# A change to a kernel

A Trainium2 kernel in raw Bass. Each change is traced through the code before it is run; then its result is given, and at the end why.

## The inputs

From the reference program:

~~~python
kernel_name = 'mk_metaformer_d1_conv_nhwc256_r4_6f48cd'
~~~

The reference program's inputs, by name, type and shape:

~~~text
x: float32 [2, 128, 16, 64]
L0_conv_t_norm: float32 [6, 64]
L0_conv_t_Win: float32 [6, 64, 296]
L0_conv_t_cw: float32 [6, 4, 160]
L0_conv_t_cb: float32 [6, 160]
L0_conv_t_dtb: float32 [6, 8]
L0_conv_t_Alog: float32 [6, 8]
L0_conv_t_D: float32 [6, 8]
L0_conv_t_gn: float32 [6, 128]
L0_conv_t_Wout: float32 [6, 128, 64]
L0_conv_b_norm: float32 [6, 64]
L0_conv_b_Win: float32 [6, 64, 296]
L0_conv_b_cw: float32 [6, 4, 160]
L0_conv_b_cb: float32 [6, 160]
L0_conv_b_dtb: float32 [6, 8]
L0_conv_b_Alog: float32 [6, 8]
L0_conv_b_D: float32 [6, 8]
L0_conv_b_gn: float32 [6, 128]
L0_conv_b_Wout: float32 [6, 128, 64]
L0_ffn_gate_w: float32 [64, 16]
L0_ffn_gate_b: float32 [16]
L0_ffn_w1: float32 [16, 64, 128]
L0_ffn_w2: float32 [16, 64, 128]
L0_ffn_w3: float32 [16, 128, 64]
~~~

## The kernel

This version passes the check below. Parts that the changes do not touch are left out, as marked.

~~~python
from contextlib import ExitStack
import concourse.bass as bass
from concourse import mybir
ALU = mybir.AluOpType
ACT = mybir.ActivationFunctionType
AX = mybir.AxisListType
F32 = mybir.dt.float32
BF16 = mybir.dt.bfloat16
P = 128
QUAD = 32
HALF = 64
NBATCH = 2
C = 64
T = 128
BANDS = 16
TOK = T * BANDS
NL = 6
NPASS = 2 * NL
NBLOCK = NBATCH * NPASS
NPAIR = 8
DIN = 128
NST = 16
HEADS = 8
HD = DIN // HEADS
DCONV = 4
PADW = DCONV - 1
CONVD = DIN + 2 * NST
PROJ = 2 * DIN + 2 * NST + HEADS
E = 16
# ... lines 30 to 32 left out
CK = 512
NCK = TOK // CK
NJ = NBATCH * HALF // 8
R_TGT = NPART * HEADS
R_HIGH = QUAD
R_SEQ = R_HIGH + NPART * HEADS
R_TOK = HALF
LL, LH, HH = range(3)
BLOCKS = ((LL, LH, HH), (LL, HH))
EM_SLOTS = 4
RING = 4
def pass_of(k):
    return k // NBATCH
def kind(k):
    return pass_of(k) % 2
class Turns:
    def __init__(self):
        self.turn, self.next, self.count = {}, 0, [0] * RING
    def take(self, *key):
        self.turn[key] = (self.next, self.count[self.next])
        self.count[self.next] += 1
        self.next = (self.next + 1) % RING
# ... lines 55 to 58 left out
    def one(self, name, n, c=0):
        if n < NBLOCK:
            self.take(name, n, c)
    def two(self, name, n, c=0):
# ... lines 63 to 68 stand in the diff
    t.one("mean", 0, 1)
    t.one("mean", 1, 0)
    t.two("dt", 0)
    t.one("dt_turned", 0)
    t.one("cum", 0)
    t.two("x", 0, 0)
    t.two("bc", 0)
    t.two("x", 0, 1)
# ... lines 77 to 102 stand in the diff
    return t.turn
def build(nc, a, out):
    with ExitStack() as ctx:
        def sb(name, shape, dt=F32):
            return ctx.enter_context(nc.sbuf_tensor(name, shape, dt))
        def sem(name):
# ... lines 109 to 115 stand in the diff
            return ring[turn[key][0]]
        ident = sb("ident", [P, P])
        identb = sb("identb", [P, P], BF16)
# ... lines 119 to 133 left out
        col = [sb(f"col{u}", [P, 5]) for u in range(2)]
        N_COL, CBX_COL, CBC_COL, D_COL, GN_COL = range(5)
# ... lines 136 to 143 left out
        xs = [sb(f"xs{u}", [P, TOK]) for u in range(2)]
        zs = [sb(f"zs{u}", [P, TOK]) for u in range(2)]
        bc = [sb(f"bc{u}", [P, CK]) for u in range(2)]
        cm = [sb(f"cm{u}", [P, CK]) for u in range(2)]
# ... lines 148 to 152 left out
        dta = sb("dta", [P, P])
        rest = sb("rest", [P, P])
        parts = [sb(f"parts{s}", [P, NPAIR, HALF], BF16) for s in range(2)]
# ... lines 156 to 163 stand in the diff
        on = [sb(f"on{u}", [P, 2 * T]) for u in range(2)]
        stat = sb("stat", [P, NJ * 2])
        stat2 = sb("stat2", [P, NJ * 2])
        s_ld = sem("x_loaded")
        s_const = sem("constants_made")
        s_rep = sem("constants_copied")
        s_wld = [sem(f"weights{u}_loaded") for u in range(2)]
        s_wp = sem("weights_prepared")
        s_wstep = sem("weight_step")
        s_ea = sem("exp_a_log")
        s_ln1, s_tp, s_x0 = sem("norm_step"), sem("norm_transposed"), sem("x0_ready")
        s_full = [sem(f"ring{i}_filled") for i in range(RING)]
        s_read = [sem(f"ring{i}_read") for i in range(RING)]
        s_xsq, s_ms, s_lnx, s_rstd, s_h = (sem(n) for n in (
            "x_squared", "x_mean_square", "x_log", "rstd_ready", "h_ready"))
        s_pdt, s_pdone = sem("dt_projected"), sem("block_projected")
        s_dtf, s_dtv, s_dtn, s_dte, s_dtl, s_dt, s_dta = (sem(n) for n in (
            "dt_copied", "dt_biased", "dt_minus_abs", "dt_exp", "dt_log1p", "dt_ready", "dta_ready"))
        s_cum, s_hi, s_rest, s_mid, s_lo, s_lt = (sem(n) for n in (
            "cum_done", "cum_hi", "cum_rest", "cum_mid", "cum_lo", "cum_rows_ready"))
        s_xs, s_bc, s_zs = sem("xs_ready"), sem("bc_ready"), sem("zs_ready")
# ... lines 185 to 192 stand in the diff
        w1s = xs[1][:].rearrange("p (e h) -> p e h", e=E)
        w2s = zs[1][:].rearrange("p (e h) -> p e h", e=E)
        w3s = sb("w3s", [P, E, C])
# ... lines 196 to 215 left out
        s_out = sem("out_stored")
        s_ew = sem("expert_weights_loaded")
        s_bt2, s_x1, s_gate, s_mix, s_prob = (sem(n) for n in (
            "conv_transposed", "x1_ready", "gate_ready", "mix_step", "prob_exp"))
        s_sel, s_gt, s_gc = (sem(n) for n in ("selectors_made", "mix_transposed", "mix_rows_copied"))
# ... lines 221 to 227 stand in the diff
        names = ("t", "b")
        def of_batch(t, n):
            return t[:, TOK // 2 * (n % 2):TOK // 2 * (n % 2 + 1)]
# ... lines 231 to 242 left out
        def conv_in(n, half, k, first, count):
            rows = slice(HALF * half, HALF * (half + 1))
            if kind(n) == 0:
                return h_t[rows, first:first + count, k:k + T]
            return h_b[rows, 8 * first:8 * (first + count), k:k + BANDS]
        def by_half(ap, half, first, count):
# ... lines 249 to 254 stand in the diff
            if kind(k) == 0:
                return ap.rearrange("p u (m t) -> p u m t", m=2)[:, :, half, :]
            return ap.rearrange("p u (m a w) -> p (u m) a w", a=2, w=HALF)[:, :, half, :]
# ... lines 258 to 278 left out
        def _(sp):
            for b in range(NBATCH):
                for half in range(2):
                    sp.dma_start(x_in[:, 8 * b:8 * (b + 1), half, :], token_rows(a["x"], b, half, 0, 8)).then_inc(s_ld, 16)
            def weights_in(g):
                l, nm, u = g // 2, names[g % 2], g % 2
                def load(dst, src, slow=False):
                    kw = {"allow_slow_non_contiguous": True} if slow else {}
# ... lines 287 to 293 stand in the diff
                    load(win[u][rows, :], a[f"{nm}_Win"][l])
                    load(col[u][rows, N_COL:N_COL + 1], a[f"{nm}_norm"][l].rearrange("(c o) -> c o", o=1), True)
                load(cw[u][:], a[f"{nm}_cw"][l].partition_broadcast(P))
                load(col[u][:, CBX_COL:CBX_COL + 1], a[f"{nm}_cb"][l, 0:DIN].rearrange("(c o) -> c o", o=1), True)
# ... lines 298 to 307 left out
            def cross(n):
                if n >= 2:
                    sp.wait_ge(s_x, 4 * (n - 1))
                else:
                    sp.wait_ge(s_x0, NCK)
# ... lines 313 to 316 left out
                                "p (a v t) -> p a v t", a=2, v=8)[:, vh],
                            of_batch(x_t, n)[HALF * vh:HALF * (vh + 1)].rearrange(
                                "p (v h t) -> p v h t", v=8, h=2)[:, :, th, :]).then_inc(s_cross, 16)
# ... lines 320 to 326 stand in the diff
            def target_rows(n, u):
                sp.wait_ge(s_lt, 2 * n + u + 1)
                if n >= 1:
                    q, count = turn["seg", n - 1, 4 * u + 3, HH]
                    sp.wait_ge(s_full[q], count + 1)
                for blk in BLOCKS[kind(n)]:
                    rows = slice(0, R_TGT) if blk == LL else slice(R_HIGH, R_HIGH + R_TGT)
                    for ab in range(2):
                        sp.dma_start(
                            rt[u][R_TGT + NPART * ab:R_TGT + NPART * (ab + 1), blk, :, :, :].rearrange(
                                "r h i t -> r h (i t)"),
                            lt[rows, n % 2, ab, 4 * u:4 * u + 4, :].rearrange("k i t -> k (i t)")).then_inc(s_rt[u], 16)
# ... lines 339 to 341 left out
            sp.wait_ge(s_rep, 12)
# ... lines 343 to 345 left out
            for k in range(NBLOCK):
                n = k + 1
                if k % 2 == 0 and k >= 2 and pass_of(k) + 1 < NPASS:
                    weights_in(pass_of(k) + 1)
# ... lines 350 to 361 stand in the diff
                sp.dma_start(w2s[rows], a["w2"].rearrange("e c h -> c e h")).then_inc(s_ew, 16)
                sp.dma_start(gate_w[rows, b, :], a["gate_w"]).then_inc(s_ew, 16)
            sp.dma_start(w3s[:], a["w3"].rearrange("e h c -> h e c")).then_inc(s_ew, 16)
            sp.dma_start(gate_b[:], a["gate_b"].partition_broadcast(P)).then_inc(s_ew, 16)
            for q in range(NCK):
                sp.wait_ge(s_acc, q + 1)
# ... lines 368 to 370 left out
            sp.wait_ge(s_out, 16 * 2 * NCK)
        @block.gpsimd
        def _(pool):
            made = [0]
            def const(ins):
                made[0] += 1
                ins.then_inc(s_const, 1)
# ... lines 378 to 406 left out
            def weights_made(g):
# ... lines 408 to 424 left out
            for s in range(2):
                const(pool.memset(parts[s][:], 0.0))
                for ab in range(2):
                    rows = slice(HALF * ab, HALF * (ab + 1))
# ... lines 429 to 455 left out
            for u in range(2):
                const(pool.memset(xdt[u][:], 0.0))
            const(pool.memset(gate_w[:], 0.0))
            const(pool.iota(rank[:], pattern=[[-1, E]], base=E, channel_multiplier=0,
# ... lines 460 to 472 stand in the diff
                    pool.wait_ge(s_cross, 64 * (2 * (k // 4) + k % 2 + 1))
# ... lines 474 to 490 stand in the diff
            made_sel = [0]
            def selector(ins):
                made_sel[0] += 1
                ins.then_inc(s_sel, 1)
# ... lines 495 to 501 left out
        def _(pe):
# ... lines 503 to 511 left out
            def take(*key):
                q, count = turn[key]
                if count:
                    pe.wait_ge(s_read[q], count)
                return ring[q][:]
            def filled(ins, *key):
                ins.then_inc(s_full[turn[key][0]], 1)
            def mean(n, c):
                pe.wait_ge(s_xsq, 2 * n + c + 1)
                o = take("mean", n, c)
                filled(pe.matmul(o, mean64[:], xsq[:, c, :], start=True, stop=True), "mean", n, c)
            def project_dt(n):
                u = pass_of(n) % 2
                pe.wait_ge(s_h, 2 * n + 2)
                pe.wait_ge(s_wp, pass_of(n) + 1)
                o = [take("dt", n, 0, half) for half in range(2)]
                for j in range(4):
                    for half in range(2):
                        rows = slice(HALF * half, HALF * (half + 1))
                        mm = pe.matmul(o[half][QUAD * j:QUAD * (j + 1), 0:2 * T], wdt[u][rows, :],
                                       conv_in(n, half, PADW, 2 * j, 2), start=True, stop=True)
                        if j == 3:
                            filled(mm, "dt", n, 0, half)
            def turn_dt(n):
                pe.wait_ge(s_dtf, 2 * (n + 1))
                o = take("dt_turned", n, 0)
                for i in range(2):
                    for h in range(2):
                        cols = slice(P * (2 * i + h), P * (2 * i + h + 1))
                        tr = pe.transpose(o[:, cols], dtf[:, cols], ident[:])
                filled(tr, "dt_turned", n, 0)
            def sum_dt(n):
                pe.wait_ge(s_dta, n + 1)
                o = take("cum", n, 0)
                mm = pe.matmul(o[:, 0:P], tri[kind(n)][:], dta[:], start=True, stop=(kind(n) == 1),
                               skip_group_check=True)
                if kind(n) == 0:
                    mm = pe.matmul(o[:, 0:P].rearrange("p (i a h) -> p i a h", a=2, h=HEADS)[:, :, 1, :], lows[:],
                                   dta[:].rearrange("p (i a h) -> p i a h", a=2, h=HEADS)[:, :, 0, :],
                                   start=False, stop=True, skip_group_check=True)
                filled(mm, "cum", n, 0)
            def turn_parts(n):
                pe.wait_ge(s_lo, n + 1)
                o = take("parts", n, 0).bitcast(BF16)
                for i in range(NPAIR):
                    tr = pe.transpose(o[0:HALF, P * i:P * (i + 1)], parts[kind(n)][:, i, :], identb[:])
                filled(tr, "parts", n, 0)
            def project_x(n, c):
                u = pass_of(n) % 2
                o = [take("x", n, c, half) for half in range(2)]
                for k in range(DCONV):
                    for half in range(2):
                        rows = slice(HALF * half, HALF * (half + 1))
                        mm = pe.matmul(o[half], wt[u][rows, k, 0:DIN], conv_in(n, half, k, 4 * c, 4),
                                       start=(k == 0), stop=(k == DCONV - 1))
                        if k == DCONV - 1:
                            filled(mm, "x", n, c, half)
            def project_z(n, c):
                u = pass_of(n) % 2
                o = [take("z", n, c, half) for half in range(2)]
                for half in range(2):
                    rows = slice(HALF * half, HALF * (half + 1))
                    mm = pe.matmul(o[half], win[u][rows, 0:DIN], conv_in(n, half, PADW, 4 * c, 4),
                                   start=True, stop=True)
                    filled(mm, "z", n, c, half)
                if c == 1:
                    pe.wait_ge(s_full[turn["z", n, 1, 1][0]], turn["z", n, 1, 1][1] + 1)
                    pe.nop().then_inc(s_pdone, 1)
            def project_bc(n):
                u = pass_of(n) % 2
                o = [take("bc", n, 0, half) for half in range(2)]
                for k in range(DCONV):
                    for j in range(4):
                        for half in range(2):
                            rows = slice(HALF * half, HALF * (half + 1))
                            mm = pe.matmul(o[half][QUAD * j:QUAD * (j + 1), 0:2 * T], wt[u][rows, k, DIN:CONVD],
# ... lines 588 to 613 stand in the diff
                    pe.wait_ge(s_lt, 2 * n + i // 4 + 1)
                for blk in BLOCKS[kind(n)]:
                    o = take("seg", n, i, blk)
                    for ab in range(2):
                        mm = pe.matmul(o[HALF * ab:HALF * (ab + 1), :].rearrange("p (h t) -> p h t", h=HEADS),
# ... lines 619 to 643 stand in the diff
                    pe.matmul(oss[HALF * half:HALF * (half + 1), 0:2 * T], wo[u][:], out_half(k, yg[c % 2][:], half),
                              start=True, stop=True)
                for half in range(2):
                    mm = pe.matmul(oss[HALF * half:HALF * (half + 1), 2 * T:4 * T], ones64[:],
                                   out_half(k, ysq[c % 2][:], half), start=True, stop=True)
                mm.then_inc(s_o, 1)
# ... lines 650 to 656 left out
            project_x(0, 0)
            project_bc(0)
            project_x(0, 1)
            pe.wait_ge(s_const, n_const[1])
# ... lines 661 to 715 stand in the diff
                    decays(n, 1)
                if n + 1 < NBLOCK:
                    mean(n + 1, 0)
            project_out(NBLOCK - 1, 3)
            pe.wait_ge(s_x, 4 * NBLOCK)
            pe.wait_ge(s_on, 4 * NBLOCK)
# ... lines 722 to 726 left out
            for j in range(NJ):
                if j % 4 == 0:
                    pe.wait_ge(s_x0, NCK + j // 4 + 1)
                mm = pe.matmul(bank[4][:, 2 * E * j:2 * E * (j + 1)], x2[:, P * j:P * j + P],
                               gate_w[:].rearrange("p b e -> p (b e)"), start=True, stop=True)
            mm.then_inc(s_gate, 1)
# ... lines 733 to 746 left out
            def experts_in(k):
                e, cols = k % E, slice(CK * (k // E), CK * (k // E) + CK)
                for b in range(2):
                    rows = slice(C * b, C * b + C)
# ... lines 751 to 754 left out
                for b in range(2):
                    rows = slice(C * b, C * b + C)
# ... lines 757 to 760 left out
            def expert_out(k):
# ... lines 762 to 765 left out
                for b in range(2):
                    mm = pe.matmul(bank[6][C * b:C * (b + 1), :], w3s[:, e, :], hidden[k % 2][b],
# ... lines 768 to 789 left out
        def _(act):
# ... lines 791 to 800 left out
            def filled(*key):
                q, count = turn[key]
                act.wait_ge(s_full[q], count + 1)
                return ring[q][:]
            def emptied(ins, *key):
                ins.then_inc(s_read[turn[key][0]], 1)
            def square_x(n, c):
                if n >= 2:
                    act.wait_ge(s_x, 4 * (n - 2) + 2 * c + 2)
                else:
                    act.wait_ge(s_x0, NCK)
                if n >= 1:
                    q, count = turn["mean", n - 1, c]
                    act.wait_ge(s_full[q], count + 1)
                act.activation(in_chunk(n, xsq[:, c, :]), x_chunk(n, c), ACT.Square).then_inc(s_xsq, 1)
            def rstd_of(n, c):
                o = filled("mean", n, c)
                if n >= 1:
                    act.wait_ge(s_h, 2 * (n - 1) + c + 1)
                act.activation(rstd[:, c, :], o, ACT.Ln, bias=eps6[:]).then_inc(s_read[turn["mean", n, c][0]], 1)
                act.wait_ge(s_read[turn["mean", n, c][0]], turn["mean", n, c][1] + 1)
                act.activation(rstd[:, c, :], rstd[:, c, :], ACT.Exp, scale=-0.5).then_inc(s_rstd, 1)
            def copy_dt(n):
                for half in range(2):
# ... lines 825 to 828 left out
                    act.activation(by_half(dtf[:], half, 0, 2), in_half(o[:, 0:2 * T]), ACT.Copy
                                   ).then_inc(s_read[turn["dt", n, 0, half][0]], 1)
                q, count = turn["dt", n, 0, 1]
                act.wait_ge(s_read[q], count + 1)
                act.nop().then_inc(s_dtf, 2)
# ... lines 834 to 842 left out
            def exps(n, i):
                p = NPAIR * n + i
                if p >= EM_SLOTS:
                    act.wait_ge(s_y, p - EM_SLOTS + 1)
                for j, blk in enumerate(BLOCKS[kind(n)]):
                    o = filled("seg", n, i, blk)
                    emptied(act.activation(em[:, p % EM_SLOTS, :, HALF * j:HALF * (j + 1)],
                                           o.rearrange("p (h t) -> p h t", h=HEADS), ACT.Exp), "seg", n, i, blk)
            def inverse_root(k, c):
                m = 4 * k + c
                act.wait_ge(s_o, m + 1)
                if m >= 2:
                    act.wait_ge(s_on, m - 1)
                act.activation(rr[c % 2][:], oss[:, 2 * T:4 * T], ACT.Ln, bias=eps6[:], scale=1.0 / DIN).then_inc(s_lnr, 1)
                act.wait_ge(s_lnr, m + 1)
# ... lines 858 to 865 stand in the diff
                    emptied(act.activation(by_half(xs[n % 2][:], half, 4 * c, 4), in_half(o), ACT.Silu,
                                           bias=col[u][:, CBX_COL:CBX_COL + 1]), "x", n, c, half)
                q, count = turn["x", n, c, 1]
                act.wait_ge(s_read[q], count + 1)
                act.nop().then_inc(s_xs, 2)
            def silu_z(n, c):
# ... lines 872 to 875 left out
                if c == 1:
                    q, count = turn["z", n, c, 1]
                    act.wait_ge(s_read[q], count + 1)
                    act.nop().then_inc(s_zs, 1)
            def silu_bc(n):
                u = pass_of(n) % 2
                if n >= 2:
                    act.wait_ge(s_cm, 64 * (n - 1))
                for half in range(2):
                    o = filled("bc", n, 0, half)
                    emptied(act.activation(by_half(bc[n % 2][:], half, 0, 2), in_half(o[:, 0:2 * T]), ACT.Silu,
                                           bias=col[u][:, CBC_COL:CBC_COL + 1]), "bc", n, 0, half)
# ... lines 888 to 893 stand in the diff
            rstd_of(0, 1)
            square_x(1, 0)
# ... lines 896 to 902 left out
            silu_bc(0)
            silu_x(0, 1)
# ... lines 905 to 948 stand in the diff
            inverse_root(NBLOCK - 1, 3)
            norm_scalar(1, eps5)
# ... lines 951 to 955 left out
            act.activation(cum_t[0:NPART * QUAD, 0:NJ // 2, :].rearrange("p j t -> p (j t)"),
                           bank[6][:].bitcast(BF16)[0:NPART * QUAD, :], ACT.Copy).then_inc(s_gc, 1)
            def copy_sum(q):
# ... lines 959 to 961 left out
                act.activation(moe, bank[6][:], ACT.Copy).then_inc(s_oc2, 1)
            for k in range(NCK * E):
                for b in range(2):
# ... lines 965 to 967 left out
                    act.activation(sil[k % 2][b], bank[2 * b][:], ACT.Silu).then_inc(s_sil, 1)
# ... lines 969 to 972 left out
        def _(dve):
# ... lines 974 to 995 left out
            def filled(*key):
                q, count = turn[key]
                dve.wait_ge(s_full[q], count + 1)
                return ring[q][:]
            def h_of(n, c):
                dve.wait_ge(s_rstd, 2 * n + c + 1)
                if n >= 1:
                    dve.wait_ge(s_pdone, n)
                dve.tensor_tensor(h_chunk(n, c), x_chunk(n, c), in_chunk(n, rstd[:, c, :]), ALU.mult).then_inc(s_h, 1)
# ... lines 1005 to 1019 left out
            def finish_dt(n):
# ... lines 1021 to 1032 left out
            def split_cum(n):
# ... lines 1034 to 1043 left out
                dve.tensor_tensor(r4, o, part(0), ALU.subtract).then_inc(s_read[turn["cum", n, 0][0]], 1)
                q, count = turn["cum", n, 0]
                dve.wait_ge(s_read[q], count + 1)
# ... lines 1047 to 1049 left out
            def rows_of_cum(n):
# ... lines 1051 to 1056 left out
                for u in range(2):
                    dve.tensor_copy(lt[0:HALF, n % 2, :, 4 * u:4 * u + 4, :].rearrange("p a i t -> p i a t"),
                                    o[0:HALF, CK * u:CK * (u + 1)].rearrange("p (i a t) -> p i a t", i=4, a=2)
# ... lines 1060 to 1099 stand in the diff
                if m >= 2:
                    dve.wait_ge(s_x, m - 1)
                dve.tensor_tensor(on[c % 2][:], oss[:, 0:2 * T], rr[c % 2][:], ALU.mult).then_inc(s_on, 1)
# ... lines 1103 to 1109 left out
            for u in range(2):
                dve.memset(lt[0:HALF, u], 0.0).then_inc(s_rep, 1)
                dve.tensor_copy(lt[R_TOK:P, u].rearrange("p a i t -> p (a i) t"), tok1h[R_TOK:P, 0:HALF].rearrange(
                    "p (o t) -> p o t", o=1).to_broadcast([HALF, 2 * NPAIR, HALF])).then_inc(s_rep, 1)
            dve.wait_ge(s_rep, 4)
            rows_of_cum(0)
            for u in range(2):
                for i in range(4):
# ... lines 1118 to 1169 stand in the diff
                v = x_in[:].rearrange("p j b c -> p (j b c)")[:, CK * c:CK * (c + 1)]
                dve.tensor_tensor(v, bank[c][:], v, ALU.add).then_inc(s_x1, 1)
            dve.wait_ge(s_x1, NCK)
# ... lines 1173 to 1175 left out
            def mixed(ins):
                made2[0] += 1
                ins.then_inc(s_mix, 1)
# ... lines 1179 to 1260 left out
~~~

## The check

Each version is built for the chip and then run in the instruction-level simulator with its race detector on. The run must end, and the outputs must be finite and agree with the reference within bounds. A version can fail by a data race, a semaphore race, a deadlock, NaN or inf, wrong values, a read of memory that it has not written, or a refusal by the build. The simulator fills memory that was never written with NaN and refuses most reads of bytes that still belong to an earlier tile. The race detector takes semaphore waits and drains, with what follows from them, as order. Queue order serves between TensorE's matmuls and transposes, except in the row-tile case below; on another engine it does not order a compute instruction's write after an earlier compute instruction's read, whatever the distance. It also counts as data races, when nothing orders them, two engines on one PSUM bank and 32-partition quadrant, reads included; two matmuls from different row tiles of one tiling mode into one bank and quadrant; and two Pool instructions in which different Q7 cores both read or both write the same 16 partitions, the cores being counted from each operand's start partition. A wait on an engine's compute instruction covers its earlier compute instructions. Most reads of SBUF or PSUM bytes last written under another tensor's name are refused, padding included.

## Change 1, to the kernel above

~~~diff
--- before.py
+++ after.py
@@ -63,6 +63,10 @@
         if n < NBLOCK:
             self.take(name, n, c, 0)
             self.take(name, n, c, 1)
+    def four(self, name, n):
+        if n < NBLOCK:
+            for j in range(4):
+                self.take(name, n, j)
 def ring_turns():
     t = Turns()
     t.one("mean", 0, 0)
@@ -77,26 +81,28 @@
     t.one("parts", 0)
     t.two("z", 0, 0)
     t.two("z", 0, 1)
+    t.four("gram", 0)
     t.seg(0, 0)
     t.seg(0, 1)
     for k in range(NBLOCK):
         n = k + 1
         t.seg(k, 2)
         t.seg(k, 3)
+        t.one("mean", n, 1)
         t.seg(k, 4)
-        t.one("mean", n, 1)
         t.seg(k, 5)
         t.two("dt", n)
         t.seg(k, 6)
         t.one("dt_turned", n)
         t.seg(k, 7)
         t.two("x", n, 0)
+        t.two("x", n, 1)
         t.one("cum", n)
+        t.two("z", n, 0)
         t.two("bc", n)
-        t.two("x", n, 1)
+        t.two("z", n, 1)
         t.one("parts", n)
-        t.two("z", n, 0)
-        t.two("z", n, 1)
+        t.four("gram", n)
         t.seg(n, 0)
         t.seg(n, 1)
         t.one("mean", n + 1, 0)
@@ -109,7 +115,7 @@
             return ctx.enter_context(nc.semaphore(name))
         turn = ring_turns()
         ring = [ctx.enter_context(nc.psum_tensor(f"ring{i}", [P, CK], F32)) for i in range(RING)]
-        gx = ctx.enter_context(nc.psum_tensor("gx", [P, CK], F32))
+        xtb = ctx.enter_context(nc.psum_tensor("xtb", [P, CK], F32))
         ybank = ctx.enter_context(nc.psum_tensor("ybank", [P, 2, CK], F32))
         oss = ctx.enter_context(nc.psum_tensor("oss", [P, CK], F32))
         def rbank(*key):
@@ -156,8 +162,9 @@
         lt = sb("lt", [P, 2, 2, NPAIR, HALF], BF16)
         rt = [sb(f"rt{u}", [P, 3, HEADS, 4, HALF], BF16) for u in range(2)]
         em = sb("em", [P, EM_SLOTS, HEADS, 3 * HALF])
-        xdt = [sb(f"xdt{u}", [P, 2 * HEADS // 2, 2, 2 * HD]) for u in range(2)]
-        yt = [sb(f"yt{u}", [P, 2 * T]) for u in range(2)]
+        gs = [sb(f"gs{u}", [P, NPAIR, 3 * HALF]) for u in range(2)]
+        xdt = [sb(f"xdt{u}", [P, 2 * HEADS, 2, 2 * HD]) for u in range(2)]
+        yt = [sb(f"yt{u}", [P, 4 * T]) for u in range(2)]
         yg = [sb(f"yg{u}", [P, 2, 2 * T]) for u in range(2)]
         ysq = [sb(f"ysq{u}", [P, 2, 2 * T]) for u in range(2)]
         rr = [sb(f"rr{u}", [P, 2 * T]) for u in range(2)]
@@ -185,8 +192,9 @@
         s_cm = sem("c_rows_placed")
         s_cross = sem("residual_crossed")
         s_rt = [sem("target_rows0_placed"), sem("target_rows1_placed")]
-        s_g, s_xdt, s_w, s_y, s_yf, s_yg, s_ysq = (sem(n) for n in (
-            "g_and_x_turned", "xdt_ready", "weighed", "y_ready", "y_bank_read", "y_gated", "y_squared"))
+        s_gram = sem("gram_copied")
+        s_xt, s_xdt, s_w, s_y, s_yf, s_yg, s_ysq = (sem(n) for n in (
+            "x_turned", "xdt_ready", "weighed", "y_ready", "y_bank_read", "y_gated", "y_squared"))
         s_o, s_lnr, s_r, s_on, s_x = (sem(n) for n in ("o_ready", "log_var", "r_ready", "o_normed", "x_updated"))
         sq = zs[0]
         x2 = xs[0]
@@ -221,7 +229,7 @@
         s_xm, s_h1, s_h2, s_gb, s_sil, s_hid, s_eo, s_oc2, s_ot, s_acc = (sem(n) for n in (
             "x_weighted", "h1_ready", "h2_ready", "mix_spread", "silu_done", "hidden_ready", "expert_out",
             "sum_copied", "sum_transposed", "accumulated"))
-        bank = ring + [gx, ybank[:, 0, :], ybank[:, 1, :], oss]
+        bank = ring + [xtb, ybank[:, 0, :], ybank[:, 1, :], oss]
         N_FIRST = 7
         n_const = [0] * 4
         N_WLD = 22
@@ -249,6 +257,8 @@
             return ap.rearrange("p (m a w) -> p m a w", a=2, w=HALF)[:, 2 * first:2 * (first + count), half, :]
         def in_half(ap):
             return ap.rearrange("p (m w) -> p m w", w=HALF)
+        def couple_of(ap, c):
+            return ap[:, 4 * T * c:4 * T * (c + 1)].rearrange("p (v a w) -> p a v w", a=2, w=HALF)
         def pair_of(ap, i):
             return ap[:, 2 * T * i:2 * T * (i + 1)].rearrange("p (m a w) -> p m a w", a=2, w=HALF)
         def out_half(k, ap, half):
@@ -287,7 +297,7 @@
                     sp.dma_start(dst, src, **kw).then_inc(s_wld[u], 16)
                 if g >= 2:
                     sp.wait_ge(s_wp, g - 1)
-                    sp.wait_ge(s_yg, NPAIR * 2 * (g - 1))
+                    sp.wait_ge(s_yg, 4 * 2 * (g - 1))
                     sp.wait_ge(s_o, 4 * 2 * (g - 1))
                 for d in range(2):
                     rows = slice(HALF * d, HALF * (d + 1))
@@ -320,7 +330,7 @@
             def c_rows(n):
                 sp.wait_ge(s_bc, 2 * (n + 1))
                 if n >= 2:
-                    sp.wait_ge(s_g, NPAIR * (n - 1))
+                    sp.wait_ge(s_gram, 4 * (n - 1))
                 for j in range(4):
                     sp.dma_start(cm[n % 2][QUAD * j:QUAD * j + NST, :],
                                  bc[n % 2][QUAD * j + NST:QUAD * (j + 1), :]).then_inc(s_cm, 16)
@@ -350,12 +360,12 @@
                 if n < NBLOCK:
                     if kind(n) == 0:
                         cross(n)
-                    c_rows(n)
                     target_rows(n, 0)
                     target_rows(n, 1)
+                    c_rows(n)
             sp.wait_ge(s_x, 4 * NBLOCK)
-            sp.wait_ge(s_yg, NPAIR * NBLOCK)
-            sp.wait_ge(s_g, NPAIR * NBLOCK)
+            sp.wait_ge(s_yg, 4 * NBLOCK)
+            sp.wait_ge(s_xt, 4 * NBLOCK)
             for b in range(2):
                 rows = slice(C * b, C * b + C)
                 sp.dma_start(w1s[rows], a["w1"].rearrange("e c h -> c e h")).then_inc(s_ew, 16)
@@ -460,13 +470,13 @@
                             allow_small_or_imprecise_dtypes=True))
             n_const[3] = made[0]
             weights_made(1)
-            def square_y(k, i):
-                p, u = NPAIR * k + i, (i // 2) % 2
-                pool.wait_ge(s_yg, p + 1)
-                if p >= 4:
-                    pool.wait_ge(s_o, p // 2 - 1)
-                pool.tensor_tensor(out=ysq[u][:, i % 2, :], in0=yg[u][:, i % 2, :], in1=yg[u][:, i % 2, :],
-                                   op=ALU.mult).then_inc(s_ysq, 1)
+            def square_y(k, c):
+                m = 4 * k + c
+                pool.wait_ge(s_yg, m + 1)
+                if m >= 2:
+                    pool.wait_ge(s_o, m - 1)
+                pool.tensor_tensor(out=ysq[c % 2][:], in0=yg[c % 2][:], in1=yg[c % 2][:], op=ALU.mult
+                                   ).then_inc(s_ysq, 1)
             def add_x(k, c):
                 pool.wait_ge(s_on, 4 * k + c + 1)
                 if kind(k) == 0 and c == 0:
@@ -474,17 +484,17 @@
                 pool.tensor_tensor(out=couple_to(k, c), in0=in_couple(k, on[c % 2][:]), in1=couple_from(k, c),
                                    op=ALU.add).then_inc(s_x, 1)
             for k in range(NBLOCK):
-                for i in range(NPAIR):
-                    square_y(k, i)
-                    if i == 0 and k >= 1:
-                        add_x(k - 1, 3)
-                    if i == 3:
-                        add_x(k, 0)
-                    if i == 5:
-                        add_x(k, 1)
-                    if i == 6 and k % 2 == 0 and k >= 2 and pass_of(k) + 1 < NPASS:
-                        weights_made(pass_of(k) + 1)
+                if k:
+                    add_x(k - 1, 3)
+                square_y(k, 0)
+                square_y(k, 1)
+                add_x(k, 0)
+                square_y(k, 2)
+                add_x(k, 1)
+                if k % 2 == 0 and k >= 2 and pass_of(k) + 1 < NPASS:
+                    weights_made(pass_of(k) + 1)
                 add_x(k, 2)
+                square_y(k, 3)
             add_x(NBLOCK - 1, 3)
             q, count = turn["seg", NBLOCK - 1, NPAIR - 1, HH]
             pool.wait_ge(s_full[q], count + 1)
@@ -588,26 +598,31 @@
                                            conv_in(n, half, k, 2 * j, 2), start=(k == 0), stop=(k == DCONV - 1))
                             if k == DCONV - 1 and j == 3:
                                 filled(mm, "bc", n, 0, half)
-            def g_and_xt(n, i):
-                p = NPAIR * n + i
-                if i == 0:
-                    pe.wait_ge(s_cm, 64 * (n + 1))
-                    pe.wait_ge(s_xs, 4 * (n + 1))
-                if p:
-                    pe.wait_ge(s_w, p)
-                rows = slice(QUAD * (i // 2), QUAD * (i // 2) + NST)
-                b, c = (pair_of(t[n % 2][rows, :], i % 2) for t in (bc, cm))
+            def gram(n):
+                pe.wait_ge(s_cm, 64 * (n + 1))
+                o = [take("gram", n, j) for j in range(4)]
                 wide = T if kind(n) == 0 else HALF
-                for ab in range(2):
-                    pe.matmul(gx[HALF * ab:HALF * (ab + 1), 0:wide], b[:, 0, ab, :], c[:, 0:wide // HALF, ab, :],
-                              start=True, stop=True)
-                for ab in range(2):
-                    pe.matmul(gx[HALF * ab:HALF * (ab + 1), wide:wide + HALF], b[:, 1, ab, :], c[:, 1, ab, :],
-                              start=True, stop=True)
-                for h in range(2):
-                    tr = pe.transpose(gx[:, 2 * T + T * h:2 * T + T * (h + 1)],
-                                      xs[n % 2][:, 2 * T * i + T * h:2 * T * i + T * (h + 1)], ident[:])
-                tr.then_inc(s_g, 1)
+                for u in range(2):
+                    at = (wide + HALF) * u
+                    for half in range(2):
+                        lo, hi = (0, wide) if half == 0 else (wide, wide + HALF)
+                        for ab in range(2):
+                            for j in range(4):
+                                rows = slice(QUAD * j, QUAD * j + NST)
+                                b, c = (pair_of(t[n % 2][rows, :], u) for t in (bc, cm))
+                                mm = pe.matmul(o[j][HALF * ab:HALF * (ab + 1), at + lo:at + hi], b[:, half, ab, :],
+                                               c[:, half:(wide // HALF if half == 0 else 2), ab, :],
+                                               start=True, stop=True)
+                                if u == 1 and half == 1 and ab == 1:
+                                    filled(mm, "gram", n, j)
+            def turn_x(n, c):
+                pe.wait_ge(s_xs, 4 * n + 2 * (c // 2) + 2)
+                if n or c:
+                    pe.wait_ge(s_xdt, 4 * n + c)
+                for i in range(4):
+                    tr = pe.transpose(xtb[:, T * i:T * (i + 1)], xs[n % 2][:, T * (4 * c + i):T * (4 * c + i + 1)],
+                                      ident[:])
+                tr.then_inc(s_xt, 1)
             def decays(n, i):
                 if i % 4 == 0:
                     pe.wait_ge(s_rt[i // 4], rt_count(n))
@@ -619,25 +634,29 @@
                                        lt[:, n % 2, ab, i, :], rt[i // 4][:, blk, :, i % 4, :], start=True, stop=True)
                     filled(mm, "seg", n, i, blk)
             def mix_states(k, i):
-                p = NPAIR * k + i
+                p, m = NPAIR * k + i, 4 * k + i // 2
                 pe.wait_ge(s_w, p + 1)
-                if p:
-                    pe.wait_ge(s_yf, p)
+                if i % 2 == 0:
+                    pe.wait_ge(s_xdt, m + 1)
+                    if m:
+                        pe.wait_ge(s_yf, m)
                 wide = T if kind(k) == 0 else HALF
+                at = T * (i % 2)
                 for first in (0, 1):
                     lo, hi = (0, wide) if first == 0 else (wide, wide + HALF)
+                    to = at + (HALF if first else 0)
                     for r in range(2):
                         for q in range(HEADS // 2):
                             for ab in range(2):
                                 rows = slice(HALF * ab, HALF * (ab + 1))
-                                o = ybank[QUAD * q:QUAD * (q + 1), ab, (HALF if first else 0):(T if first else wide)]
-                                mm = pe.matmul(o, xdt[p % 2][rows, 4 * first + q, r, :],
+                                mm = pe.matmul(ybank[QUAD * q:QUAD * (q + 1), ab, to:to + hi - lo],
+                                               xdt[m % 2][rows, 8 * (i % 2) + 4 * first + q, r, :],
                                                em[rows, p % EM_SLOTS, 2 * q + r, lo:hi],
                                                start=(first == 0 and r == 0), stop=(r == 1), skip_group_check=True)
                 mm.then_inc(s_y, 1)
             def project_out(k, c):
                 u, m = pass_of(k) % 2, 4 * k + c
-                pe.wait_ge(s_ysq, NPAIR * k + 2 * c + 2)
+                pe.wait_ge(s_ysq, m + 1)
                 if m:
                     pe.wait_ge(s_on, m)
                 for half in range(2):
@@ -661,55 +680,54 @@
             turn_parts(0)
             project_z(0, 0)
             project_z(0, 1)
-            g_and_xt(0, 0)
+            gram(0)
+            turn_x(0, 0)
             pe.wait_ge(s_rep, 12)
             decays(0, 0)
             decays(0, 1)
             for k in range(NBLOCK):
                 n = k + 1
                 more = n < NBLOCK
-                g_and_xt(k, 1)
-                mix_states(k, 0)
-                decays(k, 2)
+                turn_x(k, 1)
                 if k:
                     project_out(k - 1, 3)
-                g_and_xt(k, 2)
+                decays(k, 2)
+                mix_states(k, 0)
                 mix_states(k, 1)
                 decays(k, 3)
-                g_and_xt(k, 3)
+                turn_x(k, 2)
+                if more:
+                    mean(n, 1)
+                decays(k, 4)
+                turn_x(k, 3)
                 mix_states(k, 2)
-                decays(k, 4)
-                if more:
-                    mean(n, 1)
-                g_and_xt(k, 4)
+                decays(k, 5)
                 mix_states(k, 3)
-                decays(k, 5)
+                if more:
+                    project_dt(n)
+                decays(k, 6)
+                if more:
+                    turn_dt(n)
                 project_out(k, 0)
-                if more:
-                    project_dt(n)
-                g_and_xt(k, 5)
+                decays(k, 7)
                 mix_states(k, 4)
-                decays(k, 6)
-                if more:
-                    turn_dt(n)
+                if more:
+                    project_x(n, 0)
                 project_out(k, 1)
-                g_and_xt(k, 6)
+                if more:
+                    project_x(n, 1)
+                    sum_dt(n)
                 mix_states(k, 5)
-                decays(k, 7)
-                if more:
-                    project_x(n, 0)
-                    sum_dt(n)
+                if more:
+                    project_z(n, 0)
                     project_bc(n)
-                g_and_xt(k, 7)
+                    project_z(n, 1)
+                    turn_parts(n)
+                project_out(k, 2)
                 mix_states(k, 6)
                 if more:
-                    project_x(n, 1)
-                    turn_parts(n)
-                    project_z(n, 0)
-                    project_z(n, 1)
-                project_out(k, 2)
-                if more:
-                    g_and_xt(n, 0)
+                    gram(n)
+                    turn_x(n, 0)
                 mix_states(k, 7)
                 if more:
                     decays(n, 0)
@@ -858,8 +876,8 @@
                 act.activation(rr[c % 2][:], rr[c % 2][:], ACT.Exp, scale=-0.5).then_inc(s_r, 1)
             def silu_x(n, c):
                 if n >= 2 and c == 0:
-                    act.wait_ge(s_yg, NPAIR * (n - 1))
-                    act.wait_ge(s_g, NPAIR * (n - 1))
+                    act.wait_ge(s_yg, 4 * (n - 1))
+                    act.wait_ge(s_xt, 4 * (n - 1))
                 u = pass_of(n) % 2
                 for half in range(2):
                     o = filled("x", n, c, half)
@@ -888,6 +906,17 @@
                 q, count = turn["bc", n, 0, 1]
                 act.wait_ge(s_read[q], count + 1)
                 act.nop().then_inc(s_bc, 2)
+            def copy_gram(n):
+                w = HALF * len(BLOCKS[kind(n)])
+                for j in range(4):
+                    o = filled("gram", n, j)
+                    if n >= 2:
+                        act.wait_ge(s_w, NPAIR * (n - 2) + 2 * j + 2)
+                    emptied(act.activation(gs[n % 2][:, 2 * j:2 * j + 2, 0:w], o[:, 0:2 * w].rearrange(
+                        "p (u t) -> p u t", u=2), ACT.Copy), "gram", n, j)
+                    q, count = turn["gram", n, j]
+                    act.wait_ge(s_read[q], count + 1)
+                    act.nop().then_inc(s_gram, 1)
             square_x(0, 0)
             square_x(0, 1)
             rstd_of(0, 0)
@@ -905,44 +934,46 @@
             silu_z(0, 0)
             silu_z(0, 1)
             act.preload_act_table_set("natural_log_exp_and_others")
+            copy_gram(0)
             exps(0, 0)
             exps(0, 1)
             for k in range(NBLOCK):
                 n = k + 1
                 more = n < NBLOCK
-                exps(k, 2)
                 if k:
                     inverse_root(k - 1, 3)
+                exps(k, 2)
+                if more:
+                    square_x(n, 1)
                 exps(k, 3)
                 if more:
-                    square_x(n, 1)
+                    rstd_of(n, 1)
                 exps(k, 4)
-                if more:
-                    rstd_of(n, 1)
                 exps(k, 5)
-                inverse_root(k, 0)
                 if more:
                     copy_dt(n)
                 exps(k, 6)
+                exps(k, 7)
+                inverse_root(k, 0)
                 if more:
                     softplus(n)
                 inverse_root(k, 1)
-                exps(k, 7)
                 if more:
                     act.preload_act_table_set("silu_and_others")
                     silu_x(n, 0)
-                    silu_bc(n)
                     silu_x(n, 1)
                     silu_z(n, 0)
+                    silu_bc(n)
                     silu_z(n, 1)
                     act.preload_act_table_set("natural_log_exp_and_others")
                 if k % 2 == 0 and k >= 2 and pass_of(k) + 1 < NPASS:
                     exp_a(pass_of(k) + 1)
                 inverse_root(k, 2)
                 if more:
-                    exps(n, 0)
                     if n + 1 < NBLOCK:
                         square_x(n + 1, 0)
+                    copy_gram(n)
+                    exps(n, 0)
                     exps(n, 1)
                     if n + 1 < NBLOCK:
                         rstd_of(n + 1, 0)
@@ -1060,40 +1091,41 @@
                                     ).then_inc(s_lt, 1)
                 dve.wait_ge(s_lt, 2 * n + 2)
                 dve.nop().then_inc(s_read[turn["parts", n, 0][0]], 1)
-            def x_dt(n, i):
-                p = NPAIR * n + i
-                dve.wait_ge(s_g, p + 1)
-                if p >= 2:
-                    dve.wait_ge(s_y, p - 1)
-                v = xdt[p % 2][:].rearrange("p k r (c d) -> p k (r c) d", d=HD)[:, :, 0:4:3, :]
-                dve.tensor_tensor(v, gx[:, 2 * T:4 * T].rearrange("p (k r d) -> p k r d", r=2, d=HD),
-                                  dt[n % 2][:, 16 * i:16 * (i + 1)].rearrange("p (k r o) -> p k r o", r=2, o=1)
-                                  .to_broadcast([P, HEADS, 2, HD]), ALU.mult).then_inc(s_xdt, 1)
+            def x_dt(n, c):
+                m = 4 * n + c
+                dve.wait_ge(s_xt, m + 1)
+                if m >= 2:
+                    dve.wait_ge(s_y, 2 * (m - 1))
+                v = xdt[m % 2][:].rearrange("p k r (c d) -> p k (r c) d", d=HD)[:, :, 0:4:3, :]
+                dve.tensor_tensor(v, xtb[:].rearrange("p (k r d) -> p k r d", r=2, d=HD),
+                                  dt[n % 2][:, 32 * c:32 * (c + 1)].rearrange("p (k r o) -> p k r o", r=2, o=1)
+                                  .to_broadcast([P, 2 * HEADS, 2, HD]), ALU.mult).then_inc(s_xdt, 1)
             def weigh(n, i):
                 p = NPAIR * n + i
                 q, count = turn["seg", n, i, HH]
                 dve.wait_ge(s_read[q], count + 1)
+                dve.wait_ge(s_gram, 4 * n + i // 2 + 1)
                 wide = HALF * len(BLOCKS[kind(n)])
                 e = em[:, p % EM_SLOTS, :, 0:wide]
-                dve.tensor_tensor(e, e, gx[:, 0:wide].rearrange("p (o t) -> p o t", o=1).to_broadcast([P, HEADS, wide]),
+                dve.tensor_tensor(e, e, gs[n % 2][:, i:i + 1, 0:wide].to_broadcast([P, HEADS, wide]),
                                   ALU.mult).then_inc(s_w, 1)
-            def gate_y(k, i):
-                p, c = NPAIR * k + i, i // 2
-                u = pass_of(k) % 2
-                dve.wait_ge(s_y, p + 1)
-                for ab in range(2):
-                    ins = dve.scalar_tensor_tensor(
-                        out=pair_of(yt[p % 2][:], 0)[:, :, ab, :], in0=pair_of(xs[k % 2][:], i)[:, :, ab, :],
-                        scalar=col[u][:, D_COL:D_COL + 1],
-                        in1=ybank[:, ab, 0:T].rearrange("p (m w) -> p m w", w=HALF), op0=ALU.mult, op1=ALU.add)
-                ins.then_inc(s_yf, 1)
-                dve.wait_ge(s_yf, p + 1)
-                if i == 0:
+            def add_skip(k, c):
+                m = 4 * k + c
+                dve.wait_ge(s_y, 2 * m + 2)
+                dve.scalar_tensor_tensor(
+                    out=couple_of(yt[c % 2][:], 0), in0=couple_of(xs[k % 2][:], c),
+                    scalar=col[pass_of(k) % 2][:, D_COL:D_COL + 1],
+                    in1=ybank[:, :, 0:2 * T].rearrange("p a (v w) -> p a v w", w=HALF), op0=ALU.mult, op1=ALU.add
+                ).then_inc(s_yf, 1)
+            def gate_y(k, c):
+                m = 4 * k + c
+                dve.wait_ge(s_yf, m + 1)
+                if c == 0:
                     dve.wait_ge(s_zs, k + 1)
-                if p >= 4:
-                    dve.wait_ge(s_o, p // 2 - 1)
-                dve.tensor_tensor(yg[c % 2][:, i % 2, :], yt[p % 2][:], zs[k % 2][:, 2 * T * i:2 * T * (i + 1)],
-                                  ALU.mult).then_inc(s_yg, 1)
+                if m >= 2:
+                    dve.wait_ge(s_o, m - 1)
+                dve.tensor_tensor(yg[c % 2][:].rearrange("p u t -> p (u t)"), yt[c % 2][:],
+                                  zs[k % 2][:, 4 * T * c:4 * T * (c + 1)], ALU.mult).then_inc(s_yg, 1)
             def norm_out(k, c):
                 m = 4 * k + c
                 dve.wait_ge(s_r, m + 1)
@@ -1118,52 +1150,47 @@
                     dve.tensor_copy(rt[u][:, :, :, i, :].rearrange("p b h t -> p (b h) t"),
                                     rtmpl[:].rearrange("p b h t -> p (b h) t")).then_inc(s_rep, 1)
             dve.wait_ge(s_const, n_const[3])
+            x_dt(0, 0)
             for k in range(NBLOCK):
                 n = k + 1
                 more = n < NBLOCK
-                x_dt(k, 0)
                 weigh(k, 0)
-                if k:
-                    gate_y(k - 1, 7)
-                if more:
-                    h_of(n, 0)
+                weigh(k, 1)
                 x_dt(k, 1)
-                weigh(k, 1)
-                gate_y(k, 0)
                 if k:
                     norm_out(k - 1, 3)
+                if more:
+                    h_of(n, 0)
+                weigh(k, 2)
                 x_dt(k, 2)
-                weigh(k, 2)
+                add_skip(k, 0)
+                weigh(k, 3)
+                if more:
+                    h_of(n, 1)
+                gate_y(k, 0)
+                add_skip(k, 1)
+                weigh(k, 4)
+                if more:
+                    bias_dt(n)
                 gate_y(k, 1)
+                weigh(k, 5)
+                norm_out(k, 0)
+                weigh(k, 6)
+                weigh(k, 7)
                 x_dt(k, 3)
-                weigh(k, 3)
+                if more:
+                    finish_dt(n)
+                    split_cum(n)
+                add_skip(k, 2)
                 gate_y(k, 2)
-                if more:
-                    h_of(n, 1)
-                x_dt(k, 4)
-                weigh(k, 4)
-                gate_y(k, 3)
-                norm_out(k, 0)
-                if more:
-                    bias_dt(n)
-                x_dt(k, 5)
-                weigh(k, 5)
-                gate_y(k, 4)
-                if more:
-                    finish_dt(n)
                 norm_out(k, 1)
-                x_dt(k, 6)
-                weigh(k, 6)
-                if more:
-                    split_cum(n)
-                gate_y(k, 5)
-                x_dt(k, 7)
-                weigh(k, 7)
-                gate_y(k, 6)
                 if more:
                     rows_of_cum(n)
                 norm_out(k, 2)
-            gate_y(NBLOCK - 1, 7)
+                if more:
+                    x_dt(n, 0)
+                add_skip(k, 3)
+                gate_y(k, 3)
             norm_out(NBLOCK - 1, 3)
             for c in range(NCK):
                 dve.wait_ge(s_bt2, c + 1)
~~~

### Trace

1. Hunks in order.
- `Turns.four` adds four consecutive ring turns. `ring_turns` reorders mean/seg4, x, cum, z and bc, and adds gram.
- PSUM `gx` becomes `xtb`.
- SBUF: new `gs`, doubled `xdt` and `yt`. Semaphores `s_gram` and `s_xt` replace `s_g`.
- `couple_of` is added. In SP, `weights_in`, `c_rows` and the final waits get counts of 4 per block, and `target_rows` now precedes `c_rows`.
- Pool `square_y` works per couple.
- PE gets `gram`, `turn_x`, a couple-wise `mix_states` and a new schedule.
- ACT gets `copy_gram`, changed `silu_x` guards and a new order.
- DVE gets `x_dt` per couple, `weigh` from `gs`, `add_skip`, `gate_y` and a new order.

2. Do the PE takes follow the ring turns? In loop k PE takes seg2, seg3, mean(n,1), seg4, seg5, dt, seg6, dt_turned, seg7, x0, x1, cum, z0, bc, z1, parts, gram x4, seg(n,0), seg(n,1), mean(n+1,0). The turns list is identical. The prologue ends z(0,1), gram(0), seg(0,0), seg(0,1) in both.

3. Gram banks. Four consecutive turns over `RING = 4` give four distinct banks. Columns: kind 0 has wide 128, so `at` is 0 or 192 and the end is 384; kind 1 ends at 256. `copy_gram` reads `2 * w` = 384 or 256. Operand slices: half 0 takes `c[:, 0:wide // HALF]` and half 1 takes `c[:, 1:2]`, the old products. Every gram matmul is complete in itself, so a `start` that clears other columns' bits costs nothing, since it clears bits and not data.

4. Buffers around gram. `gs[n%2]` slots 2j, 2j+1 are rewritten after `s_w >= 8(n-2)+2j+2`, which is weigh(n-2,2j+1). `weigh` waits `s_gram >= 4n+i//2+1`, the slot's copy. `cm` is rewritten after `s_gram >= 4(n-1)`, so gram(n-2) was read out. Does anything protect the B rows of `bc` from `silu_bc(n)`, whose explicit wait is only `s_cm`? It also waits for bank bc(n) to fill, and that PE instruction follows gram(n-2). PE matmuls complete in order, so this holds. Gram's read of `bc` follows `s_cm`, whose DMAs followed `s_bc`.

5. `turn_x`. It writes 4 x 128 fp32 columns, one bank. Block `4c+i` lies in the half of `xs` written by silu_x(n,c//2), and the wait is `4n+2*(c//2)+2`: 4n+2 for c=0,1 and 4n+4 for c=2,3. Reuse of `xtb` waits `s_xdt >= 4n+c`, the previous x_dt. `x_dt` reuses `xdt[m%2]` after `s_y >= 2(m-1)`, both mixes of m-2. The shapes are k=16, r=2, d=16 against dt's 32 columns. `mix_states` picks `8*(i%2)+4*first+q`, which matches pair 2c+u, block 2u+h. The padding zeros come from Pool's full memset, behind `n_const[3]`.

6. `mix_states` accumulation. For i odd, `at` = 128, and `start` clears bits on the even pair's columns too. That pair is finished, so its data stays. In kind 1 the `first=1` columns at+64..at+127 have bits cleared by this pair's own start, so r=0 overwrites and r=1 adds. Bank ab receives only row tile ab. Overwriting `ybank` waits `s_yf >= m` on even i; odd i needs no wait, because add_skip(m) waits `s_y >= 2m+2`.

7. `add_skip` operands. `couple_of` gives p,2,4,64; `ybank[:, :, 0:2*T]` gives p,2,4,64, and v = 2*(i%2)+m agrees. It has one PSUM input and three free dims. Reading across two PSUM banks in one instruction is allowed on trn2, by the Trainium skill's page Advanced Engine Details and Errata.

8. Is `yt[c%2]` rewritten while gate_y(m-2) may still read it, both on DVE, where queue order does not serve? add_skip(m) waits on mix(2c+1). PE had waited `s_yf >= m`, that is add_skip(m-1), and gate_y(m-2) stands before that on DVE, so it is covered. `yg` and `ysq` reuse waits `s_o >= m-1`, and project_out(m-2) had itself waited for square_y(m-2).

9. `xs` and `zs` reuse. silu_x(n,0) waits `s_yg` and `s_xt >= 4(n-1)`, covering gate, add_skip and transposes of n-2. silu_z follows on the same engine with those waits satisfied. `s_pdone` comes from z(n,1), still the last projection reading h, so h_of is safe. `dt` for x_dt(n,0): split_cum waits for cum, which PE issued after `s_dta`. The body of `finish_dt` is left out.

10. Deadlock, middle trip k, kind 0, first half. decays3 needs mean(n,0) and seg2 read; exps2 needs mix(k-1,6) and project_out(k-1,3), both earlier. x_dt2 needs turn_x2 and mix1; weigh2 precedes it. turn_x3 needs x_dt2. mix2 needs weigh2 and add_skip0. project_dt needs h_of(n,1), which needs rstd_of(n,1), from mean(n,1) before decays4. seg6 HH needs copy_dt, after exps5 (mix1). project_out0 needs gate_y0, placed after h_of(n,1). mix4 needs weigh4 and add_skip1, ahead of bias_dt.

11. Second half. x(n,0) needs dt_turned read by DVE after turn_dt. project_out1 needs norm_out0, after weigh5, and inverse_root0, after exps7 (decays7, mix3). cum needs silu_x0, behind inverse_root1, so behind project_out1, which PE issues earlier. bc's second bank needs split_cum, behind x_dt3 and finish_dt. gram's fourth bank needs rows_of_cum, behind norm_out1 and mix5. c_rows(n) now waits behind target_rows(n), which needs `s_lt` and seg(k,7); nothing in rows_of_cum needs `cm`. copy_gram sits behind square_x(n+1,0), needing add_x(k,1): norm_out1 and square_y2, free. x_dt(n,0) needs turn_x(n,0) and mix5. No cycle. Kind 1 has fewer turns and its four-back turns are read as early.

12. Ends. Couple 0 of trip 0 skips the `m` waits; x_dt(0,0) precedes the loop and turn_x(0,0) precedes decays. The last trip has no n, and project_out(23,3) follows gate_y3 and square_y3. The final waits 4 * NBLOCK equal 96 increments. `weights_in` at even k waits `s_yg` and `s_o` = 4k, which are gate_y(k-1,3) and project_out(k-1,3).

13. Space. PSUM stays at 4+1+2+1 = 8 banks. SBUF grows by 12 + 4 + 2 = 18 KiB per partition. Many allocations are left out, so the total cannot be formed; this is the residual risk, with the unseen expert-stage views.

14. Weighing. No fault is met on the printed lines. The riskiest new access is add_skip's overwrite of `yt[c%2]`, closed by `pe.wait_ge(s_yf, m)` feeding `dve.wait_ge(s_y, 2 * m + 2)`. The forecast is a pass.

Verdict before the run: it passes the check (chance of passing: 84 in 100).

### Result

The version was refused by the build.

~~~text
AssertionError: scalar_tensor_tensor: in0 lowers to [[2048, 128], [64, 2], [128, 4], [1, 64]], which has 3 free dimensions of more than one element; the compiler back end takes at most two besides the partition dimension (contiguous dimensions merge: slice or rearrange the operand so that they do, or issue one scalar_tensor_tensor per outer index) (the compiler back end: "ScalarTensorTensor instruction requires 2D or 3D inputs")
  line 1286, in kernel: build(nc, args, out)
  line 1003, in build: @block.vector
  line 1166, in _: add_skip(k, 0)
  line 1115, in add_skip: dve.scalar_tensor_tensor(
~~~

## Trying a fix

The build refuses `in0` of the `dve.scalar_tensor_tensor` in `add_skip`. `[2048, 128]` is the partition dimension of `xs`, whose row is `TOK` elements. `couple_of` turns `(v a w)` into `a v w`, giving `[64, 2]`, `[128, 4]` and `[1, 64]`. These steps do not merge, so three free dimensions remain where this instruction takes two. `out` has the same order over `yt`; `in1` merges to two banks of 256 elements. The removed `gate_y` fixed `ab` in a loop; the change folded both values into one call. Step 7 of the trace counted the three dimensions but took them as legal. This repair fixes `a` per instruction, keeps the couple grain, and signals `s_yf` once, after both halves. The other printed accesses of the change use `tensor_tensor`, `activation` or TensorE instructions. No second printed `scalar_tensor_tensor` has this shape.

~~~diff
--- before.py
+++ after.py
@@ -1113,9 +1113,10 @@
                 m = 4 * k + c
                 dve.wait_ge(s_y, 2 * m + 2)
-                dve.scalar_tensor_tensor(
-                    out=couple_of(yt[c % 2][:], 0), in0=couple_of(xs[k % 2][:], c),
-                    scalar=col[pass_of(k) % 2][:, D_COL:D_COL + 1],
-                    in1=ybank[:, :, 0:2 * T].rearrange("p a (v w) -> p a v w", w=HALF), op0=ALU.mult, op1=ALU.add
-                ).then_inc(s_yf, 1)
+                for ab in range(2):
+                    ins = dve.scalar_tensor_tensor(
+                        out=couple_of(yt[c % 2][:], 0)[:, ab, :, :], in0=couple_of(xs[k % 2][:], c)[:, ab, :, :],
+                        scalar=col[pass_of(k) % 2][:, D_COL:D_COL + 1],
+                        in1=ybank[:, ab, 0:2 * T].rearrange("p (v w) -> p v w", w=HALF), op0=ALU.mult, op1=ALU.add)
+                ins.then_inc(s_yf, 1)
             def gate_y(k, c):
                 m = 4 * k + c
~~~

With `ab` fixed, `out` and `in0` have free dimensions 4 and 64, and the 256 elements of `in1` are contiguous, so the limit is met. The two writes interleave without overlap. One `s_yf` increment on the second covers the first for `gate_y` and `mix_states`, so every count stands. No space is added. The remaining risk is a fault that the early refusal hid: a race or a deadlock in the new schedule, or an access built after `add_skip`. Chance of passing: 84 in 100.

The patched version passed the check.

The pass confirms that fixing `ab` in each `scalar_tensor_tensor` of `add_skip` satisfies the build and that one `s_yf` increment per couple keeps the counts; the patched version was not run on a chip. The patch cures the fault and adds no wait. It gives up one part of the change: a couple's skip takes two instructions instead of one, and neither reads across two PSUM banks. The printed lines show no other place to mend.

## Why change 1 failed

The deciding rule comes from the build's message: a `scalar_tensor_tensor` takes at most two free dimensions of more than one element besides the partition, counted after contiguous ones merge. Before the change, the index `[:, :, ab, :]` in `gate_y` kept within it, leaving only m and w in each operand.

On a chip. The build refuses this version, so no program exists and nothing reaches a chip.

The trace in hindsight. Step 7 is where the trace went wrong. It wrote that `add_skip` "has one PSUM input and three free dims", and went on to settle only the number of PSUM inputs and the reading across two banks. Three free dimensions were taken as legal for this instruction without any rule behind it. The shape p,2,4,64 was never reduced to steps, which would have shown whether anything merges.

The diff held a clue: the removed `gate_y` issued its `scalar_tensor_tensor` once per `ab`, while `x_dt` kept a `tensor_tensor` with k, (r c) and d. The first form changed its dimension count and the second did not, so the new one needed its own check.

Step 14 therefore ranked a reuse of `yt` as the riskiest access, when the operand form of that same instruction decided the case. The ordering argument of step 8 holds, and it still holds for the patched version.

To carry over. When a change folds a per-index loop of `scalar_tensor_tensor` into one instruction, write each operand as step and count pairs, merge the contiguous ones, and check that at most two free dimensions remain; a `tensor_tensor` with three does not vouch for it.
